# A change to a kernel

A Trainium2 kernel in raw Bass. Each change is traced through the code before it is run; then its result is given, and at the end why.

## The inputs

From the reference program:

~~~python
kernel_name = 'mk_macaron_d1_jaxref_r4_7463c1'
~~~

The reference program's inputs, by name, type and shape:

~~~text
L0_attn_x: float32 [4, 1024, 256]
L0_attn_Wq: float32 [256, 256]
L0_attn_bq: float32 [256]
L0_attn_Wk: float32 [256, 256]
L0_attn_bk: float32 [256]
L0_attn_Wv: float32 [256, 256]
L0_attn_bv: float32 [256]
L0_attn_Wo: float32 [256, 256]
L0_attn_bo: float32 [256]
L0_attn_J_attn: float32 [16, 16, 16]
L0_attn_lambda_attn: float32 []
L0_ffn_Wg: float32 [256, 8]
L0_ffn_W_in: float32 [8, 256, 1024]
L0_ffn_W_out: float32 [8, 512, 256]
~~~

## The kernel

This version passes the check below. Parts that the changes do not touch are left out, as marked.

~~~python
from contextlib import ExitStack
import concourse.bass as bass
from concourse import mybir
F32 = mybir.dt.float32
F32R = mybir.dt.float32r
BF16 = mybir.dt.bfloat16
I32 = mybir.dt.int32
ALU = mybir.AluOpType
ACT = mybir.ActivationFunctionType
AX = mybir.AxisListType
P = 128
BATCH, SEQ, D = 4, 1024, 256
TOK = BATCH * SEQ
NT = TOK // P
KD = D // P
EXP, TOPK, FF = 8, 2, 512
CAP = 1280
ST = CAP // P
# ... lines 19 to 25 stand in the diff
    def __init__(self, nc, ctx):
        self.nc, self.ctx = nc, ctx
# ... lines 28 to 33 left out
    def part(self, eng):
        eng.sem_inc(self.step_sem("parted"), 1)
    def sb(self, name, shape, dt=F32, ctx=None):
        return (ctx or self.ctx).enter_context(self.nc.sbuf_tensor(name, shape, dt))
    def ps(self, name, shape, ctx=None, dt=F32):
        return (ctx or self.ctx).enter_context(self.nc.psum_tensor(f"{name}_psum", shape, dt))
    def sems_again(self, prefix, names):
        if prefix not in self.kept:
            self.kept[prefix] = self.sems(prefix, names)
        return self.kept[prefix]
    def clear_again(self, eng):
        for sems in self.kept.values():
            for sem in sems:
                eng.sem_clear(sem)
    def sem(self, name):
        return self.ctx.enter_context(self.nc.semaphore(name))
    def sems(self, prefix, names):
        return [self.sem(f"{prefix}_{n}") for n in names.split()]
def chain(kit, eng, sem):
    def link(ins):
        kit.steps[sem] = kit.steps.get(sem, 0) + 1
        ins.then_inc(kit.step_sem(sem), 1)
        eng.wait_ge(kit.step_sem(sem), kit.steps[sem])
    return link
def loop_chain(kit, eng, sem, i, steps):
    start = kit.steps.get(sem, 0)
    def link(ins):
        link.done += 1
        ins.then_inc(kit.step_sem(sem), 1)
        eng.wait_ge(kit.step_sem(sem), i * steps + (start + link.done))
    link.done = 0
# ... lines 65 to 67 left out
    kit.steps[sem] = kit.steps.get(sem, 0) + trips * steps
def constants(kit):
    nc = kit.nc
    c = {
# ... lines 72 to 76 left out
        "rank_i": kit.sb("rank_i", [P, EXP], I32),
        "spots": kit.sb("spots", [P, P]),
# ... lines 79 to 84 stand in the diff
        "stats": kit.sb("stats", [P, NT, 6]),
    }
# ... lines 87 to 89 left out
GH = 4
NG = HEADS // GH
HP = 32
# ... lines 93 to 102 stand in the diff
    x_in = kit.sems("const_x_in", "0 1 2 3")
    rank_i = c["rank_i"]
    with nc.Block() as block:
        @block.sync
        def _(sp):
            xv = x_dram.rearrange("(t p) d -> p t d", p=P)
            for q in range(4):
                n = NT // 4
                sp.dma_start(c["x"][:, q * n * D:(q + 1) * n * D].rearrange("p (t d) -> p t d", d=D),
# ... lines 112 to 119 stand in the diff
            for q in range(4):
                dve.wait_ge(x_in[q], 16)
                with nc.vector.Fori(0, NT // 4 // 4) as i:
                    for u in range(4):
                        tile_stats(nc, c, i * 4 + (q * NT // 4 + u)).then_inc(stats_done, 1)
            dve.wait_ge(stats_done, NT)
        @block.gpsimd
        def _(pool):
# ... lines 128 to 140 left out
            link(nc.gpsimd.affine_select(out=c["before_tile"][:], in_=c["before_tile"][:], compare_op=ALU.is_ge, fill=0.0,
                                         base=-1, pattern=[[1, NK]], channel_multiplier=-1))
            link(nc.gpsimd.iota(c["spots_i"][:], pattern=[[1, P]], base=0, channel_multiplier=0))
# ... lines 144 to 150 stand in the diff
    link(nc.vector.tensor_scalar(mean, mean, 0.5, None, ALU.mult))
    link(nc.vector.tensor_tensor(a, me, mo, ALU.subtract))
    link(nc.vector.tensor_tensor(a, a, a, ALU.mult))
# ... lines 154 to 160 stand in the diff
    link(nc.vector.tensor_scalar(b, b, -0.5, 1.5, ALU.mult, ALU.add))
# ... lines 162 to 164 left out
def expert_weights(kit, ctx, r):
# ... lines 166 to 184 stand in the diff
    PIECES = 4
    N = NK // PIECES
    with ExitStack() as ctx:
        sb = lambda n, s, dt=F32: kit.sb(f"r{r}_{n}", s, dt, ctx)
        ps = lambda n, s: kit.ps(f"r{r}_{n}", s, ctx)
# ... lines 190 to 195 stand in the diff
        hot_bf = sb("hot_bf", [P, TOPK, NT, EXP], BF16)
        earlier = sb("earlier", [NK, NK, EXP], BF16)
        best, rk, slot, keep, column, within = (sb(n, [P, TOPK, NT]) for n in ("best", "rk", "slot", "keep", "column", "within"))
        slot_i, tile_i, within_i, number_i = (sb(n, [P, NK], I32) for n in ("slot_i", "tile_i", "within_i", "number_i"))
        number = sb("number", [P, NK])
        den, sums = sb("den", [P, U]), sb("sums", [P, NT])
# ... lines 202 to 233 stand in the diff
            def _(dve):
# ... lines 235 to 261 left out
                nc.vector.tensor_tensor(held["lo"][0][:], held["raw"][:], held["hi"][0][:].bitcast(F32),
                                        ALU.subtract).then_inc(w_rest, 1)
# ... lines 264 to 283 left out
                for z in range(PIECES):
# ... lines 285 to 289 left out
                    nc.vector.tensor_tensor(is_within[:, kts, :], c["spots"][:].unsqueeze(1).to_broadcast([P, N, P]),
                                            flat(within)[:, kts].unsqueeze(2).to_broadcast([P, N, P]), ALU.is_equal).then_inc(within_made, 1)
                    dve.wait_ge(is_made, z + 1)
                    if z >= 2:
# ... lines 294 to 315 stand in the diff
                nc.scalar.activation(rstd[:], tmp[2][:], ACT.Sqrt).then_inc(root_done, 1)
# ... lines 317 to 340 left out
            def _(pe):
# ... lines 342 to 348 left out
                def project(t):
                    pe.wait_ge(xnT_ready, t + 1)
                    for k in range(KD):
                        last = nc.tensor.matmul(lg[t // U][:, t % U, :], xnT[t % R][:, k, :], wg[:, k, :], start=(k == 0), stop=(k == KD - 1))
                    last.then_inc(logits_done, 1)
# ... lines 354 to 368 left out
                for kt in range(NK):
# ... lines 370 to 374 left out
                    if kt % N == N - 1:
# ... lines 376 to 412 stand in the diff
                body(i, 0, True)
# ... lines 414 to 416 left out
        with nc.Block() as block:
            @block.sync
            def _(sp):
                sp.sem_inc(w_rest, NW)
# ... lines 421 to 453 stand in the diff
                def slots_lo(e, ci):
                    c0, n = CHUNKS[ci]
# ... lines 456 to 458 left out
                def body(i, u, more):
                    e = i * 2 + u
                    def hidden(ci):
# ... lines 462 to 465 left out
                        for f in range(KF):
# ... lines 467 to 473 left out
                            dve.wait_ge(hid_done, m + 1 + HID0)
                            nc.vector.tensor_copy(h_hi[h][:, f, 0:n], hid[q][:, 0:n]).then_inc(h_hi_done, 1)
# ... lines 476 to 481 stand in the diff
                        nc.vector.tensor_tensor(w_lo[1 - u][:, a:b], w_raw[:, a:b], w_hi[1 - u][:, a:b].bitcast(F32),
# ... lines 483 to 488 stand in the diff
                    if more:
# ... lines 490 to 499 left out
            def _(act):
# ... lines 501 to 506 left out
                def body(i, u, more):
                    e = i * 2 + u
                    def gelu(ci):
                        n = CHUNKS[ci][1]
                        for f in range(KF):
# ... lines 512 to 514 left out
                            act.wait_ge(hid_done, m + 1)
# ... lines 516 to 527 stand in the diff
                            act.wait_ge(w_loaded, (e + 1) * 32)
                            act.wait_ge(o_done, e * ST + O0)
# ... lines 530 to 551 left out
            def _(pe):
                pe.sem_inc(s_lo_done, 1)
                pe.sem_inc(res_ready, RES0)
                def transposes(e, u, tile, ci):
                    c0, n = CHUNKS[ci]
                    if ci == 0:
                        pe.wait_ge(slots_in[u], (tile + 1) * 16 * ST)
# ... lines 559 to 565 stand in the diff
                    e = i * 2 + u
# ... lines 567 to 583 left out
                    def down(ci):
                        c0, n = CHUNKS[ci]
                        h = (u * NC + ci) % 2
# ... lines 587 to 593 stand in the diff
                                last = nc.tensor.matmul(o_ps[(u * ST + c0 // P + j) % 2][:, 0:D],
# ... lines 595 to 608 left out
                    down(2)
# ... lines 610 to 690 stand in the diff
    proj = {"w": w, "raw": sb("w_raw", [P, PROJ_W + KD * P]), "loads": 3 + 2 * KD + 2 + 1,
            "hi": sb("w_hi", [P, PROJ_W + KD * P], F32R), "lo": sb("w_lo", [P, PROJ_W + KD * P], F32R),
# ... lines 693 to 698 stand in the diff
    for m, name in enumerate(("WqT", "WkT", "WvT")):
# ... lines 700 to 708 left out
def load_group(eng, group, packs, v_dram, gi, sem):
    qp, kp, vg = group
    rows = packs.rearrange("n a (r j) c -> n (a r) (j c)", j=GH)[bass.ds(gi, 1), :, :]
    for t, to, at, n in ((qp, 0, 0, 4 * HD), (qp, 4 * HD, 0, 2 * HD), (kp, 0, 4 * HD, 2 * HD), (kp, 2 * HD, 4 * HD, 4 * HD)):
        eng.dma_start(t[to:to + n, :, :].rearrange("p j c -> p (j c)").bitcast(F32),
                      rows[:, at:at + n, :].rearrange("o p c -> (o p) c")).then_inc(sem, 16)
    eng.dma_start(vg[:].rearrange("p t h c -> p t (h c)"),
                  v_dram[bass.ds(gi, 1), :, :, :].rearrange("o t p c -> p (o t) c")).then_inc(sem, 16)
GROUP_LOADS = 5
# ... lines 718 to 724 stand in the diff
        sb = lambda n, s, dt=F32: kit.sb(f"q_{n}", s, dt, ctx)
        ps = lambda n, s: kit.ps(f"q_{n}", s, ctx)
        mean, rstd = sb("mean", [P, NT]), sb("rstd", [P, NT])
        tmp = [sb(f"tmp{i}", [P, NT]) for i in range(3)]
        w_hi, w_lo, bias, bv, lam = (proj[n] for n in ("hi", "lo", "bias", "bv", "lam"))
# ... lines 730 to 735 left out
        tp = ps("tp", [P, KD, QC])
# ... lines 737 to 745 stand in the diff
        jt = lambda a, g: a[:, PROJ_W + g * P:PROJ_W + (g + 1) * P]
# ... lines 747 to 758 stand in the diff
                    for half in range(2):
# ... lines 760 to 789 left out
            def _(pool):
                nc.gpsimd.memset(vals[:], 0.0).then_inc(v_ready, 1)
                pool.wait_ge(v_ready, 1)
                nc.gpsimd.memset(vals[:, :, :, HD:HD + 1], 1.0).then_inc(v_ready, 1)
                with nc.gpsimd.Fori(0, 2 * BATCH) as i:
                    for g in range(KD):
                        for n, (name, hi, lo) in enumerate((("q", Q_HI, Q_LO), ("k", K_HI, K_LO), ("tk", TK_HI, TK_LO))):
                            pool.wait_ge(hi_done, i * 10 + g * 5 + (1, 3, 4)[n])
                            nc.gpsimd.tensor_tensor(pack[g][:, lo, :], full[name][g][:], pack[g][:, hi, :].bitcast(F32),
                                                    ALU.subtract).then_inc(pool_lo, 1)
# ... lines 800 to 807 stand in the diff
                    for u in range(U):
# ... lines 809 to 836 left out
                def body(b, more):
                    for half in range(2):
# ... lines 839 to 849 left out
                        for u in range(U):
# ... lines 851 to 863 stand in the diff
                def body(b, more):
                    for half in range(2):
                        i = b * 2 + half
                        for g in range(KD):
                            if g == 1 and (more or half == 0):
                                x_high(i + 1, 1 - half)
                            for m in range(2):
# ... lines 871 to 878 left out
                                else:
                                    nc.scalar.activation(full["k"][g][:], y_ps[n % 2][:], ACT.Identity,
# ... lines 881 to 886 stand in the diff
            def _(pe):
                pe.wait_ge(proj["split"], 3)
# ... lines 889 to 918 left out
                def body(b, more):
                    for half in range(2):
                        i = b * 2 + half
                        go_on = more or half == 0
                        first_products(i, half)
                        if go_on:
                            transposes(i + 1)
                        q_or_k(i, half, 1, 0)
                        tangents(i, 0)
                        q_or_k(i, half, 1, 1)
                        tangents(i, 1)
                        for u in range(U):
                            values(i, half, u)
# ... lines 932 to 937 left out
EARLY = (BATCH - 1) * HEADS * 2
def of_heads(o_dram):
    return o_dram.rearrange("g (j r) (a c) -> (g j) r a c", j=GH, a=2)
def attend(kit, c, packs, v_dram, o_dram, inv_dram, bo_dram, group, group_in):
    nc, x = kit.nc, c["x"]
    GROUPS = BATCH * NG
    NB = 3
# ... lines 945 to 952 left out
    UNITS = [(0, 0), (3, 0), (1, 0), (4, 0), (2, 0), (5, 0), (4, 1), (6, 0), (5, 1), (7, 0), (6, 1), (7, 1)]
    NU = len(UNITS)
    with ExitStack() as ctx:
        sb = lambda n, s, dt=F32: kit.sb(f"a_{n}", s, dt, ctx)
# ... lines 957 to 966 left out
        sums = sb("sums", [EARLY, QC])
# ... lines 968 to 970 left out
        o_ps = ps("o", [P, QC])
# ... lines 972 to 976 left out
        stored = kit.sems("a_stored", "0 1")
# ... lines 978 to 981 left out
        SHARE = [2] * (NS * GH)
# ... lines 983 to 1036 left out
                def body(g, u):
                    for s in range(NS):
                        for z, (kt, col, q0, w, lead) in enumerate(on_diagonal(s)):
                            if z == 0:
                                pool.wait_ge(weighed, 2 + g * NS * GH + (s + 1) * GH)
                                kit.part(pool)
                            block_w = wts[(u * NS + s) % 2][:, :, col:col + P]
                            nc.gpsimd.affine_select(out=block_w, in_=block_w, compare_op=ALU.is_ge, fill=0.0, base=0,
                                                    pattern=[[0, GH], [1, P]], channel_multiplier=-1).then_inc(cleared, 1)
# ... lines 1046 to 1089 left out
                def store(g, ch):
                    act.wait_ge(o_taken, 1 + g * 2 + ch + 1)
                    nc.scalar.dma_start(o_dram.rearrange("g p c -> (g p) c")[bass.ds(g * P, P), ch * QC:(ch + 1) * QC],
                                        o_sb[ch][:]).then_inc(stored[ch], 16)
# ... lines 1094 to 1194 left out
def project_out(kit, c, o_dram, inv_dram, wo_dram):
    nc, x = kit.nc, c["x"]
    U = QC // P
    with ExitStack() as ctx:
        wo = kit.sb("p_wo", [P, KD, D], F32, ctx)
        sums = kit.sb("p_sums", [P, QC], F32, ctx)
        o, inv, mean = ([kit.sb(f"p_{n}{u}", [P, KD, QC], F32, ctx) for u in range(2)] for n in ("o", "inv", "mean"))
        NY = U
        y_ps = [kit.ps(f"p_y{u}", [P, QC], ctx) for u in range(NY)]
        wo_in, sums_in, inverted, inv_out, averaged, y_done, y_read, stats_done = kit.sems(
            "p", "wo_in sums_in inverted inv_out averaged y_done y_read stats_done")
# ... lines 1206 to 1216 left out
                def load(b, half):
                    sp.wait_ge(averaged, b * 2 + half + 1)
                    for k in range(KD):
                        heads = bass.ds(b * HEADS + k * HK, HK)
                        sp.dma_start(o[half][:, k, :], of_heads(o_dram)[heads, 0:HD, half, :]).then_inc(o_in[half], 16)
                        sp.dma_start(inv[half][:, k, :], inv_of[heads, half:half + 1, :]
                                     .to_broadcast([HK, HD, QC])).then_inc(o_in[half], 16)
# ... lines 1224 to 1251 left out
            def _(pool):
                pool.sem_inc(y_done, 2 * U)
                with nc.gpsimd.Fori(0, BATCH) as b:
                    for half in range(2):
                        pool.wait_ge(o_in[half], (b + 1) * NL * 16)
                        kit.part(pool)
                        pool.wait_ge(y_done, (b * 2 + half + 1) * U)
                        nc.gpsimd.tensor_tensor(mean[half][:], o[half][:], inv[half][:], ALU.mult).then_inc(averaged, 1)
# ... lines 1260 to 1274 left out
def program(nc, x, w, out):
# ... lines 1276 to 1310 stand in the diff
    import concourse.bacc as bacc
# ... lines 1312 to 1333 left out
~~~

## The check

Each version is built for the chip and then run in the instruction-level simulator with its race detector on. The run must end, and the outputs must be finite and agree with the reference within bounds. A version can fail by a data race, a semaphore race, a deadlock, NaN or inf, wrong values, a read of memory that it has not written, or a refusal by the build. The simulator fills memory that was never written with NaN and refuses most reads of bytes that still belong to an earlier tile. The race detector takes semaphore waits and drains, with what follows from them, as order. Queue order serves between TensorE's matmuls and transposes, except in the row-tile case below; on another engine it does not order a compute instruction's write after an earlier compute instruction's read, whatever the distance. It also counts as data races, when nothing orders them, two engines on one PSUM bank and 32-partition quadrant, reads included; two matmuls from different row tiles of one tiling mode into one bank and quadrant; and two Pool instructions in which different Q7 cores both read or both write the same 16 partitions, the cores being counted from each operand's start partition. A wait on an engine's compute instruction covers its earlier compute instructions. Most reads of SBUF or PSUM bytes last written under another tensor's name are refused, padding included.

## Change 1, to the kernel above

~~~diff
--- before.py
+++ after.py
@@ -19,7 +19,7 @@
 KF = FF // P
 NK = TOPK * NT
 SLOTS = EXP * ST
-NOWHERE = 1 << 20
+ROW = 272
 LN_EPS = 1e-5
 CHUNKS = [(0, 512), (512, 512), (1024, 256)]
 class Kit:
@@ -79,6 +79,8 @@
         "spots_i": kit.sb("spots_i", [P, P], I32),
         "lane": kit.sb("lane", [P, 1]),
         "lane_i": kit.sb("lane_i", [P, 1], I32),
+        "aside": kit.sb("aside", [P, SLOTS]),
+        "aside_i": kit.sb("aside_i", [P, SLOTS], I32),
         "before_tile": kit.sb("before_tile", [NK, NK]),
         "wg": kit.sb("wg", [P, KD, EXP]),
         "x": kit.sb("x_res", [P, NT * D]),
@@ -93,10 +95,9 @@
 PACK = 6 * HD
 KT = SEQ // P
 QC = 512
-ZEROS = TOPK * TOK // (8 * P)
 def tile_stats(nc, c, t):
     return nc.vector.bn_stats(c["stats"][:].rearrange("p t s -> p (t s)")[:, bass.ds(t * 6, 6)], c["x"][:, bass.ds(t * D, D)])
-def build_constants(kit, c, x_dram, wg_dram, ydram):
+def build_constants(kit, c, x_dram, wg_dram, sum_dram):
     nc = kit.nc
     stats_done, wg_in, blank_ready = kit.sems("const", "stats_done wg_in blank_ready")
     c["zeroed"] = kit.sem("zeroed")
@@ -112,8 +113,8 @@
                              xv[:, q * n:(q + 1) * n, :]).then_inc(x_in[q], 16)
             sp.dma_start(c["wg"][:], wg_dram.rearrange("(k p) e -> p k e", p=P)).then_inc(wg_in, 16)
             sp.wait_ge(blank_ready, 1)
-            for q in range(ZEROS):
-                sp.dma_start(ydram[q * 8 * P:(q + 1) * 8 * P, :].rearrange("(p j) c -> p (j c)", p=P), c["blank"][:]).then_inc(c["zeroed"], 16)
+            for q in range(2):
+                sp.dma_start(sum_dram[TOK + q * CAP // 2:TOK + (q + 1) * CAP // 2, :].rearrange("(p j) c -> p (j c)", p=P), c["blank"][:]).then_inc(c["zeroed"], 16)
             sp.wait_ge(wg_in, 16)
         @block.vector
         def _(dve):
@@ -144,7 +145,9 @@
             link(nc.gpsimd.tensor_copy(c["spots"][:], c["spots_i"][:]))
             link(nc.gpsimd.iota(c["lane_i"][:], pattern=[[0, 1]], base=0, channel_multiplier=1))
             link(nc.gpsimd.tensor_copy(c["lane"][:], c["lane_i"][:]))
-def rstd_of(nc, link, mean, rstd, stats, tmp, root_ready, act_ready):
+            link(nc.gpsimd.iota(c["aside_i"][:].rearrange("p (e j) -> p e j", e=EXP), pattern=[[0, EXP], [P, ST]], base=TOK + P, channel_multiplier=1))
+            link(nc.gpsimd.tensor_copy(c["aside"][:], c["aside_i"][:]))
+def rstd_of(nc, link, mean, rstd, stats, tmp, root_ready, act_ready, done=1):
     me, qe, mo, qo = stats[:, :, 1], stats[:, :, 2], stats[:, :, 4], stats[:, :, 5]
     a, b, ve = tmp
     link(nc.vector.tensor_tensor(mean, me, mo, ALU.add))
@@ -154,7 +157,7 @@
     link(nc.vector.tensor_tensor(b, qe, qo, ALU.add))
     link(nc.vector.tensor_scalar(b, b, 1.0 / D, LN_EPS, ALU.mult, ALU.add))
     nc.vector.scalar_tensor_tensor(ve, a, 0.25, b, ALU.mult, ALU.add).then_inc(root_ready, 1)
-    nc.vector.wait_ge(act_ready, 1)
+    nc.vector.wait_ge(act_ready, done)
     link(nc.vector.reciprocal(a, rstd))
     link(nc.vector.tensor_tensor(b, a, a, ALU.mult))
     link(nc.vector.tensor_tensor(b, b, ve, ALU.mult))
@@ -166,19 +169,20 @@
     sb = lambda n, dt=F32: kit.sb(f"e{r}_{n}", [P, NIN + NOUT], dt, ctx)
     whole = lambda n: kit.sb(f"e{r}_{n}", [P, SLOTS], I32, ctx)
     return {"raw": sb("w_raw"), "hi": [sb(f"w_hi{u}", F32R) for u in range(2)], "lo": [sb(f"w_lo{u}", F32R) for u in range(2)],
-            "token": whole("token"), "y_row": whole("y_row"),
-            "slots": [kit.sb(f"e{r}_slots{u}", [P, ST * D], F32, ctx) for u in range(2)],
+            "token": whole("token"), "sum_row": whole("sum_row"),
+            "choice": [kit.sb(f"e{r}_choice{k}", [P, SLOTS], F32, ctx) for k in range(TOPK)],
+            "slots": [kit.sb(f"e{r}_slots{u}", [P, ST * ROW], F32, ctx) for u in range(2)],
             "slots_in": kit.sems(f"e{r}_slots_in", "0 1")}
 def gather_slots(pool, held, xn_dram, e, j):
     at = e * ST + j
-    pool.indirect_dma_start(held["slots"][e % 2][:, j * D:(j + 1) * D], None, xn_dram,
+    pool.indirect_dma_start(held["slots"][e % 2][:, j * ROW:(j + 1) * ROW], None, xn_dram,
                             bass.IndirectOffsetOnAxis(ap=held["token"][:, at:at + 1], axis=0)).then_inc(held["slots_in"][e % 2], 16)
 def load_weights(eng, weights, w_in_dram, w_out_dram, e, sem):
     eng.dma_start(weights["raw"][:, 0:NIN].rearrange("p (k f) -> p k f", k=KD),
                   w_in_dram.rearrange("e (k p) f -> p (e k) f", p=P)[:, bass.ds(e * KD, KD), :]).then_inc(sem, 16)
     eng.dma_start(weights["raw"][:, NIN:].rearrange("p (k d) -> p k d", k=KF),
                   w_out_dram.rearrange("e (k p) d -> p (e k) d", p=P)[:, bass.ds(e * KF, KF), :]).then_inc(sem, 16)
-def route(kit, c, r, w_in_dram, w_out_dram, xn_dram, gates, held):
+def route(kit, c, r, w_in_dram, w_out_dram, xn_dram, sum_dram, held):
     nc, x, wg = kit.nc, c["x"], c["wg"]
     CH, R, AHEAD = 2, 4, 2
     U = NT // CH
@@ -190,6 +194,7 @@
         mean, rstd = sb("mean", [P, NT]), sb("rstd", [P, NT])
         tmp = [sb(f"tmp{i}", [P, NT]) for i in range(3)]
         xn = sb("xn", [P, NT * D])
+        gates = sb("gates", [P, NT, TOPK])
         xnT = [sb(f"xnT{u}", [P, KD, P]) for u in range(R)]
         prob, pick = sb("prob", [P, U, EXP]), sb("pick", [P, U, EXP])
         hot, spot = (sb(n, [P, TOPK, NT, EXP]) for n in ("hot", "spot"))
@@ -202,32 +207,37 @@
         is_within = sb("is_within", [P, NK, P], BF16)
         is_column = [sb(f"is_column{u}", [P, N, SLOTS], BF16) for u in range(2)]
         valued = [sb(f"valued{u}", [P, N, 2 * SLOTS], BF16) for u in range(2)]
-        row, none, second = sb("row", [P, SLOTS]), sb("none", [P, SLOTS]), sb("second", [P, SLOTS])
+        row, none = sb("row", [P, SLOTS]), sb("none", [P, SLOTS])
         tp = [ps(f"tp{u}", [P, 512]) for u in range(R)]
         lg_ps = [ps(f"lg{i}", [P, 512]) for i in range(CH)]
         rank_ps, list_ps = ps("rank", [P, 512]), ps("list", [P, 512])
         lg = [a[:, 0:U * EXP].rearrange("p (t e) -> p t e", e=EXP) for a in lg_ps]
         listed_ps, per_tile = list_ps[:, 0:2 * SLOTS], list_ps[0:NK, 2 * SLOTS:2 * SLOTS + EXP]
         (root_ready, root_done, normed, tposed, xnT_ready, logits_done, centred, powered, hot_ready, tiles_counted,
-         tiles_added, ranked, numbered, is_made, lane_made, within_made, column_made, piece_read, listed, list_ready, rows_out, w_loaded, w_split, w_rest) = kit.sems_again(
+         tiles_added, ranked, numbered, is_made, lane_made, within_made, column_made, piece_read, listed, list_ready, rows_out, gates_ready, gates_out, sums_out, w_loaded, w_split, w_rest) = kit.sems_again(
             "route", "root_ready root_done normed tposed xnT_ready logits_done centred powered hot_ready tiles_counted "
-            "tiles_added ranked numbered is_made lane_made within_made column_made piece_read listed list_ready rows_out w_loaded w_split w_rest")
+            "tiles_added ranked numbered is_made lane_made within_made column_made piece_read listed list_ready rows_out gates_ready gates_out sums_out w_loaded w_split w_rest")
         with nc.Block() as block:
             @block.sync
             def _(sp):
                 load_weights(nc.sync, held, w_in_dram, w_out_dram, 0, w_loaded)
                 for q in range(NT // 4):
                     sp.wait_ge(normed, (q + 1) * 4)
-                    sp.dma_start(xn_dram.rearrange("(t p) d -> p t d", p=P)[:, q * 4:(q + 1) * 4, :],
+                    sp.dma_start(xn_dram.rearrange("(t p) d -> p t d", p=P)[:, q * 4:(q + 1) * 4, 0:D],
                                  xn[:, q * 4 * D:(q + 1) * 4 * D].rearrange("p (t d) -> p t d", d=D)).then_inc(rows_out, 16)
-                sp.wait_ge(c["zeroed"], 16 * ZEROS)
+                sp.dma_start(sum_dram[0:TOK, :].rearrange("(t p) d -> p t d", p=P), x[:].rearrange("p (t d) -> p t d", d=D)).then_inc(sums_out, 16)
+                sp.wait_ge(gates_ready, TOPK)
+                sp.dma_start(xn_dram.rearrange("(t p) d -> p t d", p=P)[:, :, D:D + TOPK], gates[:]).then_inc(gates_out, 16)
+                sp.wait_ge(c["zeroed"], 2 * 16)
+                sp.wait_ge(sums_out, 16)
             @block.gpsimd
             def _(pool):
                 link = chain(kit, pool, "pool_step")
                 link(nc.gpsimd.iota(number_i[:], pattern=[[1, NK]], base=1, channel_multiplier=0))
                 nc.gpsimd.tensor_copy(number[:], number_i[:]).then_inc(numbered, 1)
                 pool.wait_ge(rows_out, 16 * (NT // 4))
-                pool.wait_ge(list_ready, 2)
+                pool.wait_ge(gates_out, 16)
+                pool.wait_ge(list_ready, 1)
                 for j in range(ST):
                     gather_slots(nc.gpsimd, held, xn_dram, 0, j)
             @block.vector
@@ -294,22 +304,26 @@
                         dve.wait_ge(piece_read, z - 1)
                     nc.vector.tensor_tensor(valued[z % 2][:, :, SLOTS:], is_column[z % 2][:],
                                             number[:, kts].unsqueeze(2).to_broadcast([P, N, SLOTS]), ALU.mult).then_inc(column_made, 1)
+                    if z == 0:
+                        link(nc.vector.tensor_tensor(best[:], best[:], keep[:], ALU.mult))
+                        link(nc.vector.tensor_tensor(sums[:], best[:, 0, :], best[:, 1, :], ALU.add))
+                        link(nc.vector.tensor_scalar(sums[:], sums[:], 1e-9, None, ALU.max))
+                        link(nc.vector.reciprocal(sums[:], sums[:]))
+                        link(nc.vector.tensor_scalar(sums[:], sums[:], 0.5, None, ALU.mult))
+                        for k in range(TOPK):
+                            nc.vector.tensor_tensor(gates[:, :, k], best[:, k, :], sums[:], ALU.mult).then_inc(gates_ready, 1)
                 dve.wait_ge(listed, 1)
                 lane, tile = listed_ps[:, 0:SLOTS], listed_ps[:, SLOTS:]
-                link(nc.vector.tensor_scalar(none[:], tile, 0.0, float(NOWHERE), ALU.is_equal, ALU.mult))
-                link(nc.vector.tensor_scalar(second[:], tile, float(NT + 1), -float(TOK), ALU.is_ge, ALU.mult))
+                first, second = (a[:] for a in held["choice"])
+                link(nc.vector.tensor_scalar(second, tile, float(NT + 1), None, ALU.is_ge))
                 link(nc.vector.tensor_scalar(row[:], tile, float(P), -float(P), ALU.mult, ALU.add))
                 link(nc.vector.tensor_tensor(row[:], row[:], lane, ALU.add))
-                link(nc.vector.tensor_tensor(second[:], second[:], row[:], ALU.add))
-                nc.vector.tensor_scalar(held["token"][:], second[:], 0.0, None, ALU.max).then_inc(list_ready, 1)
-                nc.vector.tensor_tensor(held["y_row"][:], row[:], none[:], ALU.add).then_inc(list_ready, 1)
-                link(nc.vector.tensor_tensor(best[:], best[:], keep[:], ALU.mult))
-                link(nc.vector.tensor_tensor(sums[:], best[:, 0, :], best[:, 1, :], ALU.add))
-                link(nc.vector.tensor_scalar(sums[:], sums[:], 1e-9, None, ALU.max))
-                link(nc.vector.reciprocal(sums[:], sums[:]))
-                link(nc.vector.tensor_scalar(sums[:], sums[:], 0.5, None, ALU.mult))
-                for k in range(TOPK):
-                    link(nc.vector.tensor_tensor(gates[:, k, :], best[:, k, :], sums[:], ALU.mult))
+                link(nc.vector.scalar_tensor_tensor(row[:], second, -float(TOK), row[:], ALU.mult, ALU.add))
+                nc.vector.tensor_scalar(held["token"][:], row[:], 0.0, None, ALU.max).then_inc(list_ready, 1)
+                link(nc.vector.tensor_scalar(none[:], tile, 0.0, None, ALU.is_equal))
+                link(nc.vector.tensor_tensor(none[:], none[:], c["aside"][:], ALU.mult))
+                link(nc.vector.tensor_tensor(held["sum_row"][:], row[:], none[:], ALU.add))
+                link(nc.vector.tensor_scalar(first, second, -1.0, 1.0, ALU.mult, ALU.add))
             @block.scalar
             def _(act):
                 act.wait_ge(root_ready, 1)
@@ -376,37 +390,34 @@
                         last.then_inc(piece_read, 1)
                 pe.wait_ge(piece_read, PIECES)
                 pe.sem_inc(listed, 1)
-def experts(kit, c, r, w_in_dram, w_out_dram, xn_dram, ydram, spare, held):
+def experts(kit, c, r, w_in_dram, w_out_dram, xn_dram, sum_dram, held, out_dram):
     nc = kit.nc
     with ExitStack() as ctx:
         sb = lambda n, s, dt=F32: kit.sb(f"e{r}_{n}", s, dt, ctx)
         ps = lambda n, s: kit.ps(f"e{r}_{n}", s, ctx)
         w_raw, w_hi, w_lo = held["raw"], held["hi"], held["lo"]
-        slots, slots_in, y_row = held["slots"], held["slots_in"], held["y_row"]
+        slots, slots_in, sum_row = held["slots"], held["slots_in"], held["sum_row"]
         s_hi, s_lo = sb("s_hi", [P, KD, CAP], F32R), sb("s_lo", [P, KD, CAP], F32R)
         act_a = [sb(f"act_a{u}", [P, 512]) for u in range(2)]
         hid = [sb(f"hid{u}", [P, 512]) for u in range(2)]
         h_hi = [sb(f"h_hi{u}", [P, KF, 512], F32R) for u in range(2)]
         h_lo = [sb(f"h_lo{u}", [P, KF, 512], F32R) for u in range(2)]
-        res = [sb(f"res{u}", [P, D]) for u in range(4)]
+        res = [sb(f"res{j}", [P, D]) for j in range(ST)]
+        by_choice = [sb(f"by_choice{k}", [P, ST]) for k in range(TOPK)]
+        gate = [sb(f"gate{u}", [P, ST]) for u in range(2)]
         tp = ps("tp", [P, KD, 512])
         a_ps = [ps(f"a{u}", [P, 512]) for u in range(2)]
         g_ps = [ps(f"g{u}", [P, 512]) for u in range(2)]
         o_ps = [ps(f"o{u}", [P, 512]) for u in range(2)]
         (w_loaded, w_split, w_rest, s_tposed, s_hi_done, s_lo_done, a_done, g_done, gelu_done, hid_done,
-         h_hi_done, h_lo_done, o_done, res_ready) = kit.sems_again(
+         h_hi_done, h_lo_done, o_done, res_ready, res_free, gate_parts, gate_ready, copied) = kit.sems_again(
             "experts", "w_loaded w_split w_rest s_tposed s_hi_done s_lo_done a_done g_done gelu_done hid_done "
-            "h_hi_done h_lo_done o_done res_ready")
-        y_sent = kit.sems(f"e{r}_y_sent", "0 1 2 3")
+            "h_hi_done h_lo_done o_done res_ready res_free gate_parts gate_ready copied")
+        added = kit.sem(f"e{r}_added")
         NC, NW = len(CHUNKS), len(W_PARTS)
         w_in_at = lambda w, k, f: w[:, k * 2 * FF + f * P:k * 2 * FF + (f + 1) * P]
         w_out_at = lambda w, k: w[:, NIN + k * D:NIN + (k + 1) * D]
-        HID0, O0, RES0, Y0 = 2, 2 * ST, 2, 16
-        RB = len(res)
-        sent_in = lambda q, n: len([m for m in range(n) if m % RB == q])
-        BODY = 2 * ST
-        SENT = sent_in(0, BODY) * 16
-        assert all(sent_in(q, BODY) * 16 == SENT for q in range(RB))
+        HID0, O0, RES0 = 2, 2 * ST, 2 * ST
         m_ = lambda u, ci, f: (u * NC + ci) * KF + f
         def in_turn(eng, body):
             with eng.Fori(0, EXP // 2 - 1) as i:
@@ -421,33 +432,33 @@
                 for e in range(1, EXP):
                     sp.wait_ge(w_rest, e * NW)
                     load_weights(nc.sync, held, w_in_dram, w_out_dram, e, w_loaded)
+                if out_dram is not None:
+                    sp.wait_ge(added, EXP * ST * 16)
+                    sp.dma_start(out_dram.rearrange("(p r) d -> p (r d)", p=P), sum_dram[0:TOK, :].rearrange("(p r) d -> p (r d)", p=P)).then_inc(copied, 16)
+                    sp.wait_ge(copied, 16)
             @block.gpsimd
             def _(pool):
-                last_row = nc.gpsimd.to_reg(TOPK * TOK - 1)
-                link = chain(kit, pool, "pool_step")
-                for q in range(RB):
-                    link(nc.gpsimd.memset(res[q][:], 0.0))
-                for q in range(RB):
-                    nc.gpsimd.dma_start(spare[q], res[q][:, 0:16]).then_inc(y_sent[q], Y0)
+                last_row = nc.gpsimd.to_reg(TOK + CAP - 1)
                 def send(e, ci):
                     c0, n = CHUNKS[ci]
                     for j in range(c0 // P, (c0 + n) // P):
                         pool.wait_ge(res_ready, e * ST + j + 1 + RES0)
                         kit.part(pool)
-                        b = e % 2 * ST + j
                         at = e * ST + j
-                        nc.gpsimd.indirect_dma_start(ydram, bass.IndirectOffsetOnAxis(ap=y_row[:, at:at + 1], axis=0), res[b % RB][:], None,
-                                                     bounds_check=last_row, oob_is_err=False).then_inc(y_sent[b % RB], 16)
+                        nc.gpsimd.indirect_dma_start(sum_dram, bass.IndirectOffsetOnAxis(ap=sum_row[:, at:at + 1], axis=0), res[j][:], None,
+                                                     bounds_check=last_row, oob_is_err=True, compute_op=ALU.add).then_inc(added, 16)
                 for e in range(EXP):
                     if e + 1 < EXP:
                         if e:
                             pool.wait_ge(s_tposed, e * NC)
                         for j in range(ST):
                             gather_slots(nc.gpsimd, held, xn_dram, e + 1, j)
+                    if e:
+                        pool.wait_ge(added, e * ST * 16)
+                    pool.sem_inc(res_free, 1)
                     for ci in range(NC):
                         send(e, ci)
-                for q in range(RB):
-                    pool.wait_ge(y_sent[q], Y0 + EXP // 2 * SENT)
+                pool.wait_ge(added, EXP * ST * 16)
             @block.vector
             def _(dve):
                 dve.sem_inc(o_done, O0)
@@ -476,6 +487,14 @@
                             dve.wait_ge(h_hi_done, m + 1)
                             nc.vector.tensor_tensor(h_lo[h][:, f, 0:n], hid[q][:, 0:n],
                                                     h_hi[h][:, f, 0:n].bitcast(F32), ALU.subtract).then_inc(h_lo_done, 1)
+                    def gates(e, u, tile):
+                        dve.wait_ge(slots_in[u], (tile + 1) * 16 * ST)
+                        for k in range(TOPK):
+                            nc.vector.tensor_tensor(by_choice[k][:], slots[u][:].rearrange("p (j w) -> p j w", w=ROW)[:, :, D + k],
+                                                    held["choice"][k][:, bass.ds(e * ST, ST)], ALU.mult).then_inc(gate_parts, 1)
+                        dve.wait_ge(gate_parts, (e + 1) * TOPK)
+                        dve.wait_ge(res_ready, (e + 1) * ST)
+                        nc.vector.tensor_tensor(gate[u][:], by_choice[0][:], by_choice[1][:], ALU.add).then_inc(gate_ready, 1)
                     def weights_rest(z):
                         a, b = W_PARTS[z]
                         dve.wait_ge(w_split, e * NW + z + 1)
@@ -483,6 +502,7 @@
                                                 ALU.subtract).then_inc(w_rest, 1)
                     hidden(0)
                     slots_lo(e, 2)
+                    gates(e, u, i)
                     if more:
                         weights_rest(0)
                     hidden(1)
@@ -516,12 +536,13 @@
                             nc.scalar.activation(act_a[q][:, 0:n], a_ps[q][:, 0:n], ACT.Gelu).then_inc(gelu_done, 1)
                     def results(ci):
                         c0, n = CHUNKS[ci]
+                        if ci == 0:
+                            act.wait_ge(res_free, e + 1)
+                            act.wait_ge(gate_ready, e + 1)
                         for j in range(c0 // P, (c0 + n) // P):
                             m = e * ST + j
                             act.wait_ge(o_done, m + 1 + O0)
-                            b = u * ST + j
-                            act.wait_ge(y_sent[b % RB], Y0 + SENT * i + b // RB * 16)
-                            nc.scalar.copy(res[b % RB][:], o_ps[(u * ST + j) % 2][:, 0:D]).then_inc(res_ready, 1)
+                            nc.scalar.activation(res[j][:], o_ps[(u * ST + j) % 2][:, 0:D], ACT.Copy, scale=gate[u][:, j:j + 1]).then_inc(res_ready, 1)
                     def weights_high(z):
                         a, b = W_PARTS[z]
                         if z == 0:
@@ -559,7 +580,7 @@
                     pe.wait_ge(s_lo_done, e * NC + ci + 1)
                     for j in range(n // P):
                         for k in range(KD):
-                            at = (c0 // P + j) * D + k * P
+                            at = (c0 // P + j) * ROW + k * P
                             last = nc.tensor.transpose(tp[:, k, j * P:(j + 1) * P], slots[u][:, at:at + P], c["ident"][:])
                     last.then_inc(s_tposed, 1)
                 def body(i, u, more):
@@ -587,7 +608,7 @@
                         pe.wait_ge(h_lo_done, e * NC * KF + (ci + 1) * KF + HID0)
                         for j in range(n // P):
                             m = e * ST + c0 // P + j
-                            pe.wait_ge(res_ready, m + 1)
+                            pe.wait_ge(res_ready, m + 1 + RES0 - 2)
                             terms = [(w, s, k) for k in range(KF)
                                      for w, s in ((w_hi[u], h_hi[h]), (w_lo[u], h_hi[h]), (w_hi[u], h_lo[h]))]
                             for z, (w, s, k) in enumerate(terms):
@@ -610,81 +631,6 @@
                 transposes(0, 0, 0, 0)
                 transposes(0, 0, 0, 1)
                 in_turn(nc.tensor, body)
-def combine(kit, c, r, ydram, gates, out_dram, proj=None):
-    nc, x = kit.nc, c["x"]
-    U, NB = 4, 4
-    with ExitStack() as ctx:
-        y = [kit.sb(f"c{r}_y{u}", [P, TOPK, U, D], F32, ctx) for u in range(NB)]
-        scaled, first, mixed, stored, stats_done = kit.sems_again("combine", "scaled first mixed stored stats_done")
-        y_in = kit.sems_again("combine_y_in", "0 1 2 3")
-        gate = lambda k, t: gates[:].rearrange("p k t -> p (k t)")[:, bass.ds(t + k * NT, 1)]
-        with nc.Block() as block:
-            @block.sync
-            def _(sp):
-                yv = ydram.rearrange("(k t p) d -> p k t d", k=TOPK, p=P)
-                def load(s, u):
-                    for k in range(TOPK):
-                        sp.dma_start(y[u][:, k, :, :], yv[:, k, bass.ds(s * U, U), :]).then_inc(y_in[u], 16)
-                def store(s):
-                    if out_dram is not None:
-                        sp.dma_start(out_dram.rearrange("(t p) d -> p t d", p=P)[:, bass.ds(s * U, U), :],
-                                     x[:].rearrange("p (t d) -> p t d", d=D)[:, bass.ds(s * U, U), :]).then_inc(stored, 16)
-                for u in range(NB):
-                    load(u, u)
-                if proj is not None:
-                    load_projections(sp, proj)
-                with nc.sync.Fori(0, NT // U // NB - 1) as i:
-                    for u in range(NB):
-                        s = i * NB + u
-                        sp.wait_ge(mixed, (s + 1) * U)
-                        load(s + NB, u)
-                        store(s)
-                for s in range(NT // U - NB, NT // U):
-                    sp.wait_ge(mixed, (s + 1) * U)
-                    store(s)
-                if out_dram is not None:
-                    sp.wait_ge(stored, NT // U * 16)
-            @block.gpsimd
-            def _(pool):
-                with nc.gpsimd.Fori(0, NT // U // NB) as i:
-                    for u in range(NB):
-                        s = i * NB + u
-                        pool.wait_ge(scaled, (s + 1) * U)
-                        kit.part(pool)
-                        xs = x[:, bass.ds(s * (U * D), U * D)]
-                        nc.gpsimd.tensor_tensor(xs, xs, y[u][:, 0, :, :].rearrange("p t d -> p (t d)"), ALU.add).then_inc(first, 1)
-            @block.vector
-            def _(dve):
-                with nc.vector.Fori(0, NT // U // NB) as i:
-                    for u in range(NB):
-                        s = i * NB + u
-                        dve.wait_ge(y_in[u], (i + 1) * 16 * TOPK)
-                        dve.wait_ge(first, s + 1)
-                        for v in range(U):
-                            t = s * U + v
-                            xt = x[:, bass.ds(t * D, D)]
-                            nc.vector.scalar_tensor_tensor(xt, y[u][:, 1, v, :], gate(1, t), xt, ALU.mult, ALU.add).then_inc(mixed, 1)
-                        if out_dram is None:
-                            dve.wait_ge(mixed, (s + 1) * U)
-                            for v in range(U):
-                                tile_stats(nc, c, s * U + v).then_inc(stats_done, 1)
-                if out_dram is None:
-                    dve.wait_ge(stats_done, NT)
-                if proj is not None:
-                    dve.wait_ge(proj["split"], 1)
-                    nc.vector.tensor_tensor(proj["lo"][:], proj["raw"][:], proj["hi"][:].bitcast(F32), ALU.subtract).then_inc(proj["split"], 1)
-                    nc.vector.tensor_scalar(proj["bias"][:, 2, :], proj["bias"][:, 0, :], 0.25, None, ALU.mult).then_inc(proj["split"], 1)
-            @block.scalar
-            def _(act):
-                with nc.scalar.Fori(0, NT // U // NB) as i:
-                    for u in range(NB):
-                        s = i * NB + u
-                        act.wait_ge(y_in[u], (i + 1) * 16 * TOPK)
-                        for v in range(U):
-                            nc.scalar.activation(y[u][:, 0, v, :], y[u][:, 0, v, :], ACT.Copy, scale=gate(0, s * U + v)).then_inc(scaled, 1)
-                if proj is not None:
-                    act.wait_ge(proj["in"], proj["loads"] * 16)
-                    nc.scalar.copy(proj["hi"][:], proj["raw"][:]).then_inc(proj["split"], 1)
 PROJ_W = 3 * KD * D
 def projections(kit, ctx, w):
     sb = lambda n, s, dt=F32: kit.sb(f"q_{n}", s, dt, ctx)
@@ -693,6 +639,7 @@
             "bias": sb("bias", [P, 3, KD]),
             "bv": sb("bv", [P, D]), "lam": sb("lam", [P, 1])}
     proj["in"], proj["split"] = kit.sems("q", "w_in w_split")
+    proj["x_in"] = kit.sems("q_x_in", "0 1 2 3")
     return proj
 def load_projections(eng, proj):
     w, loaded = proj["w"], proj["in"]
@@ -718,7 +665,7 @@
 def group_tiles(kit, ctx, u):
     return (kit.sb(f"a_qp{u}", [PACK + 1, GH, SEQ], F32R, ctx), kit.sb(f"a_kp{u}", [PACK + 1, GH, SEQ], F32R, ctx),
             kit.sb(f"a_vg{u}", [P, KT, GH, HP], F32, ctx))
-def project(kit, c, proj, packs, v_dram, group, group_in):
+def project(kit, c, proj, sum_dram, packs, v_dram, group, group_in):
     nc, x = kit.nc, c["x"]
     U = QC // P
     with ExitStack() as ctx:
@@ -737,9 +684,9 @@
         y_ps = [ps(f"y{u}", [P, QC]) for u in range(2)]
         t_ps = [ps(f"t{u}", [P, QC]) for u in range(KD)]
         v_ps = [ps(f"v{u}", [P, QC]) for u in range(2)]
-        (v_ready, root_ready, root_done, normed, tposed, x_hi_done, x_lo_done,
+        (stats_done, v_ready, root_ready, root_done, normed, tposed, x_hi_done, x_lo_done,
          y_done, full_done, hi_done, lo_done, tq_rest, t_done, t_read, v_done, v_read, v_out, pool_lo) = kit.sems(
-            "q", "v_ready root_ready root_done normed tposed x_hi_done x_lo_done "
+            "q", "stats_done v_ready root_ready root_done normed tposed x_hi_done x_lo_done "
             "y_done full_done hi_done lo_done tq_rest t_done t_read v_done v_read v_out pool_lo")
         q_out, k_out = kit.sems("q_q_out", "0 1"), kit.sems("q_k_out", "0 1")
         wt = lambda a, m, k, e0, n: a[:, (m * KD + k) * D + e0:(m * KD + k) * D + e0 + n]
@@ -747,12 +694,22 @@
         Q_HI, T_HI, Q_LO, T_LO, K_HI, TK_HI, K_LO, TK_LO = range(8)
         HALF, OUTS = GH * HD, 2 * 16
         def in_turn(eng, body):
-            with eng.Fori(0, BATCH - 1) as b:
+            body(0, True)
+            with eng.Fori(1, BATCH - 1) as b:
                 body(b, True)
             body(BATCH - 1, False)
+        BT = NT // BATCH
         with nc.Block() as block:
             @block.sync
             def _(sp):
+                rows = lambda a: a.rearrange("p (t d) -> p t d", d=D)
+                def reload(b):
+                    sp.dma_start(rows(x[:])[:, b * BT:(b + 1) * BT, :],
+                                 sum_dram[b * SEQ:(b + 1) * SEQ, :].rearrange("(t p) d -> p t d", p=P)).then_inc(proj["x_in"][b], 16)
+                reload(0)
+                load_projections(sp, proj)
+                for b in range(1, BATCH):
+                    reload(b)
                 for sem, n in ((pool_lo, 6), (tq_rest, 2), (lo_done, 2), (t_read, 2), (full_done, 8), (v_out, 16)) + tuple((out, OUTS) for out in q_out + k_out):
                     sp.sem_inc(sem, n)
                 def body(b):
@@ -800,8 +757,14 @@
             @block.vector
             def _(dve):
                 link = chain(kit, dve, "dve_step")
-                rstd_of(nc, link, mean[:], rstd[:], c["stats"], [a[:] for a in tmp], root_ready, root_done)
-                dve.wait_ge(v_ready, 2)
+                def statistics(b0, b1, done):
+                    for b in range(b0, b1):
+                        dve.wait_ge(proj["x_in"][b], 16)
+                        for t in range(b * BT, (b + 1) * BT):
+                            tile_stats(nc, c, t).then_inc(stats_done, 1)
+                    dve.wait_ge(stats_done, b1 * BT)
+                    ts = slice(b0 * BT, b1 * BT)
+                    rstd_of(nc, link, mean[:, ts], rstd[:, ts], c["stats"][:, ts, :], [a[:, ts] for a in tmp], root_ready, root_done, done)
                 dve.sem_inc(tposed, 1)
                 def norm(i):
                     dve.wait_ge(tposed, i + 1)
@@ -851,13 +814,22 @@
                             dve.wait_ge(v_done, i * U + u + 1)
                             nc.vector.tensor_tensor(vals[:, u, :, 0:HD], v_ps[u % 2][:, 0:D].rearrange("p (h c) -> p h c", c=HD),
                                                     bv[:].rearrange("p (h c) -> p h c", c=HD), ALU.add).then_inc(v_read, 1)
+                        if type(b) is int and b == 0 and half == 0:
+                            statistics(1, BATCH, 2)
+                statistics(0, 1, 1)
                 norm(0)
+                dve.wait_ge(proj["split"], 1)
+                nc.vector.tensor_tensor(proj["lo"][:], proj["raw"][:], proj["hi"][:].bitcast(F32), ALU.subtract).then_inc(proj["split"], 1)
+                nc.vector.tensor_scalar(proj["bias"][:, 2, :], proj["bias"][:, 0, :], 0.25, None, ALU.mult).then_inc(proj["split"], 1)
                 x_rest(0, 0)
+                dve.wait_ge(v_ready, 2)
                 in_turn(nc.vector, body)
             @block.scalar
             def _(act):
-                act.wait_ge(root_ready, 1)
-                nc.scalar.activation(rstd[:], tmp[2][:], ACT.Sqrt).then_inc(root_done, 1)
+                def roots(b0, b1, done):
+                    act.wait_ge(root_ready, done)
+                    ts = slice(b0 * BT, b1 * BT)
+                    nc.scalar.activation(rstd[:, ts], tmp[2][:, ts], ACT.Sqrt).then_inc(root_done, 1)
                 def x_high(i, half):
                     act.wait_ge(tposed, i + 2)
                     nc.scalar.copy(x_hi[half][:], tp[:]).then_inc(x_hi_done, 1)
@@ -881,6 +853,11 @@
                                                          bias=bias[:, 1, g:g + 1]).then_inc(full_done, 1)
                                 nc.scalar.activation(full[names[1]][g][:], y_ps[n % 2][:], ACT.Tanh,
                                                      bias=bias[:, m, g:g + 1]).then_inc(full_done, 1)
+                        if type(b) is int and b == 0 and half == 0:
+                            roots(1, BATCH, 2)
+                roots(0, 1, 1)
+                act.wait_ge(proj["in"], proj["loads"] * 16)
+                nc.scalar.copy(proj["hi"][:], proj["raw"][:]).then_inc(proj["split"], 1)
                 x_high(0, 0)
                 in_turn(nc.scalar, body)
             @block.tensor
@@ -1276,35 +1253,31 @@
     with ExitStack() as ctx:
         kit = Kit(nc, ctx)
         c = constants(kit)
-        gates = kit.sb("gates", [P, TOPK, NT])
         scratch = lambda name, shape: nc.dram_tensor(name, shape, F32, kind="Internal").ap()
-        xn_dram = scratch("normalized", (TOK, D))
-        ydram = scratch("choice_rows", (TOPK * TOK, D))
-        spare = scratch("spare", (4, P, 16))
+        xn_dram = scratch("normalized", (TOK, ROW))
+        sum_dram = scratch("sums", (TOK + CAP, D))
         packs = scratch("packs", (BATCH * NG, 8, GH * HD, SEQ))
         v_dram = scratch("values", (BATCH * NG, KT, P, GH * HP))
         o_dram = scratch("attended", (BATCH * NG, P, SEQ))
         inv_dram = scratch("inverse_sums", (P, QC))
-        def mixture(r):
+        def mixture(r, out_dram):
             with ExitStack() as both:
                 held = expert_weights(kit, both, r)
-                route(kit, c, r, w["W_in"], w["W_out"], xn_dram, gates, held)
-                experts(kit, c, r, w["W_in"], w["W_out"], xn_dram, ydram, spare, held)
+                route(kit, c, r, w["W_in"], w["W_out"], xn_dram, sum_dram, held)
+                experts(kit, c, r, w["W_in"], w["W_out"], xn_dram, sum_dram, held, out_dram)
         with ExitStack() as first:
-            c["blank"] = kit.sb("blank", [P, 8 * D], F32, first)
-            build_constants(kit, c, x, w["Wg"], ydram)
-            mixture(0)
+            c["blank"] = kit.sb("blank", [P, ST // 2 * D], F32, first)
+            build_constants(kit, c, x, w["Wg"], sum_dram)
+            mixture(0, None)
         with ExitStack() as attention:
             group = group_tiles(kit, attention, 0)
             group_in = kit.sem("a_loaded_0")
             with ExitStack() as projecting:
                 proj = projections(kit, projecting, w)
-                combine(kit, c, 0, ydram, gates, None, proj)
-                project(kit, c, proj, packs, v_dram, group, group_in)
+                project(kit, c, proj, sum_dram, packs, v_dram, group, group_in)
             attend(kit, c, packs, v_dram, o_dram, inv_dram, w["bo"], group, group_in)
         project_out(kit, c, o_dram, inv_dram, w["WoT"])
-        mixture(1)
-        combine(kit, c, 1, ydram, gates, out)
+        mixture(1, out)
 _NAMES = ["Wg", "W_in", "W_out", "WqT", "WkT", "WvT", "WoT", "bq", "bk", "bv", "bo", "J", "lam"]
 def kernel(**inputs):
     import numpy as np
~~~

### Trace

1. The hunks in order.
- `NOWHERE` goes; `ROW = 272`.
- Constants `aside`, `aside_i` [128, 80].
- `build_constants` zeroes `sum_dram` rows 4096 to 5375; `rstd_of` gains `done`.
- `held` gains `sum_row`, `choice`; `slots` and `gather_slots` use 272 columns.
- `route`: local `gates`; DMAs into `xn_dram` columns 0:256 and 256:258, and `x` into `sum_dram`; semaphores `gates_ready`, `gates_out`, `sums_out`; gate arithmetic moves to z = 0; new list arithmetic.
- `experts`: ten `res`, `by_choice`, `gate`; RES0 = 20; accumulating scatter on `added`; `res_free`, `gate_parts`, `gate_ready`, `copied`; scaled copy; transposes step by ROW.
- `combine` is removed.
- `project`: reloads `x`, splits the statistics, takes over the weight split; `in_turn` peels b = 0.
- `program`: `xn_dram` (4096, 272), `sum_dram` (5376, 256), `blank` 1280 columns.

2. Zero fill. Each DMA covers 640 rows = 128 × 5, so 5 × 256 = 1280 floats per partition, equal to `blank`. Two DMAs give 32, and `sp.wait_ge(c["zeroed"], 2 * 16)` matches. The memset of `blank` is left out.

3. Row numbers. `tile` holds kt + 1, from 1 to 64, or 0 for an empty slot. For tile = 1, lane 5: row = 5. For tile = 33, lane 5: 33·128 − 128 + 5 − 4096 = 5. For tile = 64, lane 127: 4095. An empty slot has row −128; `aside` = 4224 + 128j + p, so `sum_row` = 4096 + 128j + p, at most 5375 = `last_row`. One expert's 1280 destinations are distinct, since a token's two choices are different experts. No scatter index is out of bounds or repeated.

4. Route ordering on VectorE. The five moved instructions are linked, and the two `gates` writes touch disjoint columns and raise `gates_ready` to 2, which SyncE awaits. Where `best` and `keep` are produced is left out. In the tail, `row` is last written by a linked instruction, then only read. `token` signals `list_ready` 1, the value Pool now awaits. `sum_row` and `choice` are first read in the next block.

5. Who writes `xn_dram` before the gather? Pool waits `rows_out` 128, `gates_out` 16, `list_ready` 1. The writers are `[:, q * 4:(q + 1) * 4, 0:D]`, columns 0 to 255, and `[:, :, D:D + TOPK]`, columns 256 and 257. The gather is `held["slots"][e % 2][:, j * ROW:(j + 1) * ROW], None, xn_dram`: the source is the whole tensor, indexed on axis 0, 272 floats per row. For e = 0, j = 0 it fills `slots[0][:, 0:272]` from 128 rows, columns 258 to 271 included. Could any other line write them? `xn_dram` is passed only to `route` and `experts`; `build_constants` receives `sum_dram` alone; the SyncE body of `route` is printed whole, and `experts` only gathers. In the passing code the row was 256 wide and fully written. So 14 columns × 128 partitions of never-written DRAM, NaN in the simulator, are read by the first gather, for any input and any schedule.

6. Does that NaN reach arithmetic? The transposes read `(c0 // P + j) * ROW + k * P`, offsets 0 to 255 of each row; `gates` reads `D + k`, offsets 256 and 257. Offsets 258 to 271 are never consumed. The outputs would stay finite; the fault is the read itself, which the check lists as a failure.

7. `slots` reuse. VectorE now reads `slots[u]` in `gates(e)`. The gather of e + 2 overwrites it in Pool's trip e + 1, after `send(e, ·)` waited on `res_ready` for expert e. ScalarE makes those results only after `gate_ready` e + 1, a later VectorE instruction than the reads. For e = 0: `gate_ready` 1, `res_ready` 21 to 30, then the gather of expert 2. Ordered.

8. `by_choice` and `gate`. The add waits `gate_parts` 2(e + 1). The next expert's writes of `by_choice` follow `hidden(1)`, whose `dve.wait_ge(h_hi_done, m + 1)` covers earlier VectorE work. `gate[u]` waits `res_ready` (e + 1)·10: 10 and 20 are met by `pe.sem_inc(res_ready, RES0)`; for e = 2, 30 means expert 0's ten results; for e = 7, 80 means experts 0 to 5. That is the last reader of `gate[u]`.

9. `o_ps` and `res`. TensorE waits m + 19: m = 0, 1 pass at 20; m = 2 needs 21, result 0, the same bank; m = 79 needs 98, result 77. ScalarE rewrites `res[j]` after `res_free` e + 1, raised after `added` reaches 160e. The Trainium skill, "DMA: Bandwidth & Descriptors", warns that an accumulate beside another access of the same bytes loses writes, and that a shared semaphore misleads at partial counts. Pool waits for the full 160e before issuing expert e's scatters, so both warnings are met. The removed `y_sent` waits are replaced by this. `sums_out` and `zeroed` are awaited in the earlier block. The final copy waits 1280, then `copied`.

10. Deadlock in `experts`? Pool's trip e needs `s_tposed` 3e, the value it awaited before, then its own scatters of e − 1. `gates(e)` needs gathers issued in trip e − 1 and results of e − 2. Every arrow points to an earlier expert, so no cycle shows.

11. `project`. `combine` took with it the statistics, `load_projections` and the `split` steps; all return here. `statistics(0, 1, 1)` waits `x_in[0]`, `stats_done` 8, `root_done` 1. `statistics(1, BATCH, 2)` waits 32 and `root_done` 2, on slices 8:32 disjoint from 0:8. `split` runs ScalarE 1, VectorE 2 and 3, TensorE waits 3. ScalarE's `roots(1, BATCH, 2)` sits at the same point, after half 0 of b = 0. Where `norm(2)` stands is left out.

12. Space and operands. In `experts`: `x` 32 KiB, weights 60, `slots` 21.25, `s_hi`/`s_lo` 20, `act_a`/`hid` 8, `h` 32, `res` 10, `blank` 5: about 188 KiB plus small constants, under the 208 KiB usable. PSUM is unchanged. The accumulate is issued from GpSimd as required. The gate store has 4096 runs of 8 bytes, far below the descriptor limit. The pointer-scaled Copy from PSUM on ScalarE uses fp32 operands.

13. Weighing. The semaphore counts, indices and buffer reuses close on printed lines. One fault is certain: the first gather in `route` of round 0 reads `xn_dram` columns 258 to 271, which nothing writes. It comes before all of `experts` and `project`. The report could be worded as NaN met by the DMA, and a pass needs the simulator to tolerate copying unused unwritten padding. The forecast is a failure by a read of unwritten memory.

Verdict before the run: it reads memory that it has not written, or goes out of bounds (chance of passing: 22 in 100).

### Result

The version produced NaN or inf.

~~~text
NonfiniteError: normalized has 1792 nan elements, 5.147058823529411% of the runs that the gather moves
~~~

## Trying a fix

Step 5 found this fault. The message's `normalized` is `xn_dram`; 1792 NaN elements are the step's 14 padding columns times 128 gathered rows, and 5.147 percent is 14/272. The padding must be written before any gather; `blank` holds zeros without more SBUF.

~~~diff
--- before.py
+++ after.py
@@ -98,5 +98,5 @@
 def tile_stats(nc, c, t):
     return nc.vector.bn_stats(c["stats"][:].rearrange("p t s -> p (t s)")[:, bass.ds(t * 6, 6)], c["x"][:, bass.ds(t * D, D)])
-def build_constants(kit, c, x_dram, wg_dram, sum_dram):
+def build_constants(kit, c, x_dram, wg_dram, sum_dram, xn_dram):
     nc = kit.nc
     stats_done, wg_in, blank_ready = kit.sems("const", "stats_done wg_in blank_ready")
@@ -116,4 +116,6 @@
             for q in range(2):
                 sp.dma_start(sum_dram[TOK + q * CAP // 2:TOK + (q + 1) * CAP // 2, :].rearrange("(p j) c -> p (j c)", p=P), c["blank"][:]).then_inc(c["zeroed"], 16)
+            sp.dma_start(xn_dram.rearrange("(t p) d -> p t d", p=P)[:, :, D + TOPK:ROW],
+                         c["blank"][:, 0:NT * (ROW - D - TOPK)].rearrange("p (t d) -> p t d", t=NT)).then_inc(c["zeroed"], 16)
             sp.wait_ge(wg_in, 16)
         @block.vector
@@ -222,4 +224,5 @@
             def _(sp):
                 load_weights(nc.sync, held, w_in_dram, w_out_dram, 0, w_loaded)
+                sp.wait_ge(c["zeroed"], 3 * 16)
                 for q in range(NT // 4):
                     sp.wait_ge(normed, (q + 1) * 4)
@@ -229,5 +232,4 @@
                 sp.wait_ge(gates_ready, TOPK)
                 sp.dma_start(xn_dram.rearrange("(t p) d -> p t d", p=P)[:, :, D:D + TOPK], gates[:]).then_inc(gates_out, 16)
-                sp.wait_ge(c["zeroed"], 2 * 16)
                 sp.wait_ge(sums_out, 16)
             @block.gpsimd
@@ -1268,5 +1270,5 @@
         with ExitStack() as first:
             c["blank"] = kit.sb("blank", [P, ST // 2 * D], F32, first)
-            build_constants(kit, c, x, w["Wg"], sum_dram)
+            build_constants(kit, c, x, w["Wg"], sum_dram, xn_dram)
             mixture(0, None)
         with ExitStack() as attention:
~~~

The new DMA writes columns 258 to 271 of all 4096 rows, from 448 of the 1280 zeros per partition. SyncE now awaits `zeroed` 48 before the row stores, so Pool's waits on `rows_out` and `gates_out` order the gather after it. Round 1 keeps the padding, and the count stays met. No SBUF is added. The remaining risk is a second fault in `experts` or `project`, which the first gather's failure hid. Chance of passing: 72 in 100.

The patched version passed the check.

The pass confirms that writing columns 258 to 271 before the gathers removes the fault; the patched version was not run on a chip. The padding is now written before it is read, but no arithmetic uses it, so the patch changes no output and only satisfies the check. That `blank` holds zeros rests on its left-out memset. `sp.wait_ge(c["zeroed"], 3 * 16)` stands before the row stores, though a place just before the `gates_out` store would also order the gathers.

## Why change 1 failed

The deciding rule comes from the message: the simulator refuses NaN in the data that a gather moves, whether or not it is used later. In the original kernel the same gather moved rows of width `D`, which the `rows_out` stores wrote in full.

By the code only the checker objects: the transposes and `gates(e, u, tile)` leave the padding unread, so it reaches no arithmetic (not run on a chip).

The trace in hindsight. Step 5 decided it. The message settles step 13's doubts: unused padding is not tolerated, and the report is worded as NaN met by the gather. The run of the patched version showed no second fault.

Step 10 overstates with "Every arrow points to an earlier expert": `send(e, ci)` waits `res_ready` e·10 + j + 21, a result of expert e itself, and `results` waits `res_free` and `gate_ready` at e + 1, raised for the same expert. These form no cycle; the patched version keeps them.

Step 3 (contents of `tile` and `lane`) and step 12 (NIN, NOUT) rested on left-out lines; steps 2, 4 and 11 flagged theirs. Step 4 is wrong that `choice` is first read in the next block: `second` is `held["choice"][1]`, and the tail of `route` reads it for `row` and for `first`. Its write is linked, so the order holds.

To carry over. When a DRAM scratch row is widened with padding and an indirect gather moves whole rows, list the column ranges that each store writes and confirm that they cover the full row width before the first gather, whether or not the padding is used later.
